# Graph attention score stage: key-plus-edge and value-plus-edge additions merged into one Vector instruction, with the node table reordered to value then key

A Trainium2 kernel in raw Bass, reviewed for correctness before it was run.

## The reference

~~~python
import numpy as np
import jax
import jax.numpy as jnp
def _softmax(x, axis=-1):
    return jax.nn.softmax(x, axis=axis)
def _gelu(x):
    return jax.nn.gelu(x, approximate=True)
def _silu(x):
    return jax.nn.silu(x)
def _sigmoid(x):
    return jax.nn.sigmoid(x)
def _layernorm(x, axis=-1, eps=1e-05):
    m = jnp.mean(x, axis=axis, keepdims=True)
    v = jnp.var(x, axis=axis, keepdims=True)
    return (x - m) / jnp.sqrt(v + eps)
def _scatter_add(tgt, idx, src, axis=0):
    return tgt.at[idx].add(src)
def _segment_sum(src, seg, n):
    return jax.ops.segment_sum(src, seg, n)
kernel_name = 'mk_gnn_ffn_d1_gnn_r8_88466e'
def setup_inputs(seed: int=0):
    np.random.seed(seed)
    _w = jnp.asarray
    def _rec_inputs():
        import jax
        import jax.numpy as jnp
        _gk = jax.random.key(seed)
        x = -8.776e-05 + 1 * jax.random.normal(jax.random.fold_in(_gk, 1), (6250, 256), jnp.float32)
        _s = jax.random.randint(jax.random.fold_in(_gk, 2), (50000,), 0, 6250, jnp.int32)
        _d = jax.random.randint(jax.random.fold_in(_gk, 3), (50000,), 0, 6250, jnp.int32)
        _loop = jnp.arange(6250, dtype=jnp.int32)
        src = jnp.concatenate([_s, _d, _loop])
        dst = jnp.concatenate([_d, _s, _loop])
        _o = jnp.argsort(dst, stable=True)
        src = src[_o]
        dst = dst[_o]
        edge_attr_256 = 2.93046e-05 + 1.00006 * jax.random.normal(jax.random.fold_in(_gk, 11), (106250, 256), jnp.float32)
        return (x, src, dst, edge_attr_256)
    x, src, dst, edge_attr_256 = _rec_inputs()
    def _L0_gnn_setup():
        import jax, jax.numpy as jnp
        import numpy as np
        N, E, D = (2500, 40000, 256)
        H, C = (8, 32)
        key = jax.random.key(seed)
        ks = jax.random.split(key, 12)
        s = 1.0 / np.sqrt(D)
        return {'x': jax.random.normal(ks[0], (N, D), jnp.float32), 'edge_index': jax.random.randint(ks[1], (2, E), 0, N, jnp.int64), 'edge_attr': jax.random.normal(ks[2], (E, D), jnp.float32), 'Wq': jax.random.normal(ks[3], (D, H * C), jnp.float32) * s, 'bq': jnp.zeros((H * C,), jnp.float32), 'Wk': jax.random.normal(ks[4], (D, H * C), jnp.float32) * s, 'bk': jnp.zeros((H * C,), jnp.float32), 'Wv': jax.random.normal(ks[5], (D, H * C), jnp.float32) * s, 'bv': jnp.zeros((H * C,), jnp.float32), 'We': jax.random.normal(ks[6], (D, H * C), jnp.float32) * s, 'Ws': jax.random.normal(ks[7], (D, H * C), jnp.float32) * s, 'bs': jnp.zeros((H * C,), jnp.float32)}
    _L0_gnn_all = _L0_gnn_setup()
    _L0_gnn_in = {k: v for k, v in _L0_gnn_all.items() if k in ('Wq', 'bq', 'Wk', 'bk', 'Wv', 'bv', 'We', 'Ws', 'bs')}
    del _L0_gnn_all
    def _L0_ffn_setup():
        import jax, jax.numpy as jnp
        import numpy as np
        D_MODEL = 256
        EXPERT_DIM = 512
        NUM_EXPERTS = 8
        TOP_K = 2
        SEQ_LEN = 256
        BATCH = 2
        key = jax.random.key(seed)
        ks = jax.random.split(key, 8)
        s = 0.02
        x = jax.random.normal(ks[0], (SEQ_LEN, BATCH, D_MODEL), dtype=jnp.float32)
        Wg = jax.random.normal(ks[1], (D_MODEL, NUM_EXPERTS), dtype=jnp.float32) * s
        bg = jax.random.normal(ks[2], (NUM_EXPERTS,), dtype=jnp.float32) * s
        bias = jnp.zeros((NUM_EXPERTS,), dtype=jnp.float32)
        W1 = jax.random.normal(ks[3], (NUM_EXPERTS, D_MODEL, EXPERT_DIM), dtype=jnp.float32) * s
        b1 = jax.random.normal(ks[4], (NUM_EXPERTS, EXPERT_DIM), dtype=jnp.float32) * s
        W2 = jax.random.normal(ks[5], (NUM_EXPERTS, EXPERT_DIM, D_MODEL), dtype=jnp.float32) * s
        b2 = jax.random.normal(ks[6], (NUM_EXPERTS, D_MODEL), dtype=jnp.float32) * s
        return {'x': x, 'Wg': Wg, 'bg': bg, 'bias': bias, 'W1': W1, 'b1': b1, 'W2': W2, 'b2': b2}
    _L0_ffn_all = _L0_ffn_setup()
    _L0_ffn_in = {k: v for k, v in _L0_ffn_all.items() if k in ('Wg', 'bg', 'bias', 'W1', 'b1', 'W2', 'b2')}
    del _L0_ffn_all
    return {'x': x, 'src': src, 'dst': dst, 'edge_attr_256': edge_attr_256, 'L0_gnn_Wq': _L0_gnn_in['Wq'], 'L0_gnn_bq': _L0_gnn_in['bq'], 'L0_gnn_Wk': _L0_gnn_in['Wk'], 'L0_gnn_bk': _L0_gnn_in['bk'], 'L0_gnn_Wv': _L0_gnn_in['Wv'], 'L0_gnn_bv': _L0_gnn_in['bv'], 'L0_gnn_We': _L0_gnn_in['We'], 'L0_gnn_Ws': _L0_gnn_in['Ws'], 'L0_gnn_bs': _L0_gnn_in['bs'], 'L0_ffn_Wg': _L0_ffn_in['Wg'], 'L0_ffn_bg': _L0_ffn_in['bg'], 'L0_ffn_bias': _L0_ffn_in['bias'], 'L0_ffn_W1': _L0_ffn_in['W1'], 'L0_ffn_b1': _L0_ffn_in['b1'], 'L0_ffn_W2': _L0_ffn_in['W2'], 'L0_ffn_b2': _L0_ffn_in['b2']}
def reference(x, src, dst, edge_attr_256, L0_gnn_Wq, L0_gnn_bq, L0_gnn_Wk, L0_gnn_bk, L0_gnn_Wv, L0_gnn_bv, L0_gnn_We, L0_gnn_Ws, L0_gnn_bs, L0_ffn_Wg, L0_ffn_bg, L0_ffn_bias, L0_ffn_W1, L0_ffn_b1, L0_ffn_W2, L0_ffn_b2):
    import jax
    import jax.numpy as jnp
    def _L0_gnn_ref(x, edge_index, edge_attr, Wq, bq, Wk, bk, Wv, bv, We, Ws, bs):
        import jax, jax.numpy as jnp
        import numpy as np
        N, E, D = (2500, 40000, 256)
        H, C = (8, 32)
        n = x.shape[0]
        src, dst = (edge_index[0], edge_index[1])
        q = (x @ Wq + bq).reshape(n, H, C)
        k = (x @ Wk + bk).reshape(n, H, C)
        v = (x @ Wv + bv).reshape(n, H, C)
        e = (edge_attr @ We).reshape(-1, H, C)
        kj = k[src] + e
        alpha = jnp.einsum('ehc,ehc->eh', q[dst], kj) / jnp.sqrt(jnp.float32(C))
        amax = jax.ops.segment_max(alpha, dst, num_segments=n)
        ea = jnp.exp(alpha - amax[dst])
        denom = jax.ops.segment_sum(ea, dst, num_segments=n)
        alpha = ea / (denom[dst] + 1e-16)
        msg = (v[src] + e) * alpha[:, :, None]
        out = jax.ops.segment_sum(msg, dst, num_segments=n)
        out = out.reshape(n, H * C) + (x @ Ws + bs)
        return out
    def _L0_ffn_ref(x, Wg, bg, bias, W1, b1, W2, b2):
        import jax, jax.numpy as jnp
        import numpy as np
        D_MODEL = 256
        EXPERT_DIM = 512
        NUM_EXPERTS = 8
        TOP_K = 2
        SEQ_LEN = 256
        BATCH = 2
        x_flat = x.reshape(-1, D_MODEL)
        gate_logits = x_flat @ Wg + bg + bias
        topk_vals, topk_idx = jax.lax.top_k(gate_logits, TOP_K)
        topk_w = jax.nn.softmax(topk_vals, axis=-1)
        combine = (jax.nn.one_hot(topk_idx, NUM_EXPERTS, dtype=x.dtype) * topk_w[..., None]).sum(axis=1)
        h = jax.nn.relu(jnp.einsum('td,edh->teh', x_flat, W1) + b1)
        y = jnp.einsum('teh,ehd->ted', h, W2) + b2
        out = jnp.einsum('ted,te->td', y, combine)
        return out.reshape(x.shape)
    edge_index = jnp.stack([src, dst])
    x = x + _L0_gnn_ref(_layernorm(x, axis=-1), edge_index, edge_attr_256, L0_gnn_Wq, L0_gnn_bq, L0_gnn_Wk, L0_gnn_bk, L0_gnn_Wv, L0_gnn_bv, L0_gnn_We, L0_gnn_Ws, L0_gnn_bs)
    x = x + _L0_ffn_ref(_layernorm(x, axis=-1)[None], L0_ffn_Wg, L0_ffn_bg, L0_ffn_bias, L0_ffn_W1, L0_ffn_b1, L0_ffn_W2, L0_ffn_b2)[0]
    return x
_drawn_inputs = setup_inputs
def setup_inputs(seed=0):
    import zlib
    import numpy as np
    out = dict(_drawn_inputs(seed))
    spreads = {'L0_gnn_bq': (0.0, 0.1),
     'L0_gnn_bk': (0.0, 2.0),
     'L0_gnn_bv': (0.0, 0.1),
     'L0_gnn_bs': (0.0, 0.1),
     'L0_ffn_bias': (0.0, 0.27)}
    factors = {'L0_ffn_bg': 6.558, 'L0_ffn_b1': 21.366, 'L0_ffn_b2': 6.105}
    for name, (base, spread) in spreads.items():
        noise = np.random.default_rng([zlib.crc32(name.encode()), seed]).standard_normal(out[name].shape)
        drawn = base * np.exp(spread * noise) if base else spread * noise
        out[name] = jnp.asarray(drawn.astype(out[name].dtype))
    for name, factor in factors.items():
        out[name] = (out[name] * factor).astype(out[name].dtype)
    return out
~~~

## The kernel before

This version passed the check below.

Parts that the change does not touch are left out, as marked.

~~~python
from contextlib import ExitStack
import concourse.bass as bass
from concourse import mybir
F32 = mybir.dt.float32
I32 = mybir.dt.int32
ALU = mybir.AluOpType
ACT = mybir.ActivationFunctionType
AX_X = mybir.AxisListType.X
P = 128
H = 8
CH = 16
BIG = 2.0 ** 100
PAD_DST = 1 << 20
LN_EPS = 1e-5
N_KV = 4
N_A = 4
N_W = 4
TOP = 2
def ceil_div(a, b):
    return -(-a // b)
def gnn_ffn(nc, x, src, dst, edge_attr, Wq, bq, Wk, bk, Wv, bv, We, Ws, bs, Wg, bg, gbias, W1, b1, W2, b2, out):
    N, D = x.shape
    E = edge_attr.shape[0]
    C = D // H
    KD = D // P
    NT = ceil_div(N, P)
    ET = ceil_div(E, P)
    NTAIL = N - (NT - 1) * P
    ETAIL = E - (ET - 1) * P
    NR = NT * P
    NCH = ceil_div(NT + ET - 1, CH)
    NCH += 1 - NCH % 2
    IT = NCH * CH
    IB = ceil_div(IT, P)
    RB = ceil_div(ET, P)
    SCALE = float(C) ** -0.5
    CP = C + 1
    UW = H * CP
    NE, _, F = W1.shape
    KF = F // P
    NB = (NR * TOP + NE * (P - 1)) // P
    assert D == 2 * P and H * C == D and 0 < ETAIL < P and NT < P
    with ExitStack() as ctx:
        def sb(name, shape, dt=F32, c=ctx):
            return c.enter_context(nc.sbuf_tensor(name, shape, dt))
        def sem(name, c=ctx):
            return c.enter_context(nc.semaphore(name))
        def counters(c, **credits):
            sems = {n: sem(n, c) for n in credits}
            def at(name, i):
                return i + (credits[name] + 1)
            def grant(eng, *names):
                for n in names:
                    eng.sem_inc(sems[n], credits[n])
            return sems, at, grant
        def layernorm_stats(dve, over_tiles, s, rows, stat, mv, vp, sd, r, rstd):
            v = nc.vector
            r0, r1, r2, r3 = r
            def stats(j, par):
                v.bn_stats(flat(stat[:, :, :])[:, bass.ds(j * 6, 6)], rows[:, bass.ds(j * D, D)]).then_inc(s["stat_ready"], 1)
            def then(ins, count):
                ins.then_inc(s["ln_step"], 1)
# ... lines 63 to 70 left out
            then(v.reciprocal(r0[:, :], sd[:, :]), 1)
            then(v.tensor_tensor(r1[:, :], r0[:, :], r0[:, :], ALU.mult), 2)
            then(v.tensor_tensor(r2[:, :], r1[:, :], vp[:, :], ALU.mult), 3)
            then(v.tensor_scalar(r3[:, :], r2[:, :], -0.5, 1.5, ALU.mult, ALU.add), 4)
            then(v.tensor_tensor(rstd[:, :], r0[:, :], r3[:, :], ALU.mult), 5)
            dve.sem_inc(s["dve_pace"], 1)
        def dram(name, shape, dt=F32):
            return nc.dram_tensor(name, shape, dt, kind="Internal").ap()
        src_rows = dram("src_rows", (ET, P), I32)
        sel_rows = dram("sel_rows", (ET, P), I32)
        run_rows = dram("run_rows", (ET, P), I32)
        run_table = dram("run_table", (IT, H, P))
        kv_table = dram("kv_table", (NR, 2 * D))
        skip_table = dram("skip_table", (NR, D))
        sorted_x = dram("sorted_x", (NB * P, D))
        sorted_y = dram("sorted_y", (NB * P, D))
        ident = sb("ident", [P, P])
        ones = sb("ones", [P, P])
        iota_free = sb("iota_free", [P, P])
        iota_part = sb("iota_part", [P, 1])
        src_idx = sb("src_idx", [P, IT], I32)
        dst_loc = sb("dst_loc", [P, IT])
        mask = sb("mask", [P, IT])
        item_node_tile = sb("item_node_tile", [1, IT], I32)
        item_row = sb("item_row", [1, IT], I32)
# ... lines 96 to 101 left out
        q_sb = sb("q_sb", [P, NT + 1, D])
        acc = sb("acc", [P, NT + 1, UW])
        def flat(ap):
            return ap.rearrange("p j d -> p (j d)")
# ... lines 106 to 111 left out
        with ExitStack() as c1:
            def sb1(name, shape, dt=F32):
                return sb(name, shape, dt, c1)
            def ps1(name, shape):
                return c1.enter_context(nc.psum_tensor(name, shape, F32))
# ... lines 117 to 170 left out
            IH = IT // 2
            assert IH <= 512
            def rows_in(b, total=IT):
                return min(P, total - b * P)
            block = c1.enter_context(nc.Block())
            @block.sync
            def _(sp):
                with nc.allow_non_contiguous_dma(reason="the short tail row of the edge lists"):
                    nb = full // P
                    if nb:
                        sp.dma_start(dst_sb[:, 0:nb, :], dst[0:nb * P * P].rearrange("(b p e) -> p b e", p=P, e=P)).then_inc(dst_loaded, 16)
                    sp.dma_start(dst_sb[0:full - nb * P, nb, :],
                                 dst[nb * P * P:full * P].rearrange("(p e) -> p e", e=P)).then_inc(dst_loaded, 16)
                    sp.dma_start(last_dst[:, :], dst[full * P - 1:full * P].rearrange("(t e) -> t e", t=1)).then_inc(last_loaded, 16)
                for i, w in enumerate((Wq, Wk, Wv, Ws)):
                    sp.dma_start(w4[:, :, i * D:(i + 1) * D], w.rearrange("(k p) n -> p k n", p=P)).then_inc(proj_loaded, 16)
                for i, b in enumerate((bq, bk, bv, bs)):
                    sp.dma_start(b4[:, i * D:(i + 1) * D],
                                 b.rearrange("(o n) -> o n", o=1).to_broadcast([P, D])).then_inc(proj_loaded, 16)
                sp.dma_start(x_sb[:, 0:NT - 1, :], x[0:(NT - 1) * P, :].rearrange("(j p) d -> p j d", p=P)).then_inc(proj_loaded, 16)
                sp.wait_ge(tail_zeroed, 1)
                sp.dma_start(x_sb[0:NTAIL, NT - 1, :], x[(NT - 1) * P:N, :]).then_inc(proj_loaded, 16)
                with nc.allow_non_contiguous_dma(reason="the short tail row of the edge lists"):
                    sp.wait_ge(pads_set, 3)
                    for rows, edges in ((src_rows, src), (sel_rows, dst), (run_rows, dst)):
                        sp.dma_start(rows[0:full, :], edges[0:full * P].rearrange("(t e) -> t e", e=P)).then_inc(rows_written, 16)
                        sp.dma_start(rows[full:ET, pad:P], edges[full * P:E].rearrange("(t e) -> t e", t=1)).then_inc(rows_written, 16)
                    sp.dma_start(src_rows[full:ET, 0:pad], pad_src[0:1, 0:pad]).then_inc(rows_written, 16)
                    sp.dma_start(sel_rows[full:ET, 0:pad], pad_dst[0:1, 0:pad]).then_inc(rows_written, 16)
# ... lines 200 to 202 left out
                    for b in range(IB):
                        n = rows_in(b)
                        sp.dma_start(run_table[b * P:b * P + n, :, :],
                                     run_f[0:n, b:b + 1, :].to_broadcast([n, H, P])).then_inc(run_written, 16)
                    sp.wait_ge(run_written, 16 * IB)
            @block.gpsimd
            def _(pool):
                nc.gpsimd.memset(pad_src[:, :], 0).then_inc(pads_set, 1)
                nc.gpsimd.memset(pad_dst[:, :], PAD_DST).then_inc(pads_set, 1)
                pool.wait_ge(last_loaded, 16)
                nc.gpsimd.tensor_copy(pad_run[:, :], last_dst[:, :].to_broadcast([1, P])).then_inc(pads_set, 1)
                nc.gpsimd.iota(if_i[:, :], [[1, P]], base=0, channel_multiplier=0).then_inc(iotas, 1)
                nc.gpsimd.iota(pp_i[:, :], [[1, 1]], base=0, channel_multiplier=1).then_inc(iotas, 1)
# ... lines 216 to 220 left out
                for rows, got, got_sem in ((run_rows, run_g, gathered[0]), (src_rows, src_g, gathered[1]),
                                           (sel_rows, sel_g, gathered[2])):
                    for b in range(IB):
                        n = rows_in(b)
                        nc.gpsimd.indirect_dma_start(
                            out=got[0:n, b, :], out_offset=None, in_=rows,
                            in_offset=bass.IndirectOffsetOnAxis(ap=t_idx[0:n, b:b + 1], axis=0)).then_inc(got_sem, 16)
            @block.vector
            def _(dve):
# ... lines 230 to 249 left out
                then(v.tensor_copy(lasts[0:full - nb * P, nb:nb + 1], dst_sb[0:full - nb * P, nb, P - 1:P]))
                then(v.tensor_tensor(below[:, :, :], lasts[:, None, :].to_broadcast([P, NT, RB]),
                                     thr[:, :, None].to_broadcast([P, NT, RB]), ALU.is_lt))
                v.tensor_reduce(below_n[:, :], below[:, :, :], AX_X, ALU.add).then_inc(below_ready, 1)
                dve.wait_ge(step_summed, 1)
# ... lines 255 to 279 left out
                v.tensor_copy(item_row[:, :], r_rep[0:1, :])
                for k, (got, flt) in enumerate(((run_g, run_f), (src_g, src_f), (sel_g, sel_f))):
                    dve.wait_ge(gathered[k], 16 * IB)
                    scale = BIG if k == 0 else 1.0
# ... lines 284 to 318 left out
        with ExitStack() as c2:
            def sb2(name, shape, dt=F32):
                return sb(name, shape, dt, c2)
            def ps2(name, shape):
                return c2.enter_context(nc.psum_tensor(name, shape, F32))
# ... lines 324 to 333 left out
            xnT = [sb2(f"xnT{i}", [P, D]) for i in range(2)]
            kv_out = [sb2(f"kv_out{i}", [P, 2 * D]) for i in range(2)]
            skip_out = [sb2(f"skip_out{i}", [P, D]) for i in range(2)]
            ps_t = [ps2(f"ps_t{i}", [P, 512]) for i in range(2)]
            ps_p = [ps2(f"ps_p{i}", [P, 1024]) for i in range(2)]
            s, at, grant = counters(c2, stat_ready=0, aggregated=0, ln_step=0, var_ready=0, sd_ready=0, xn_ready=0, xn_turned=2,
                                    xnT_ready=2, projected=2, q_out=2, kv_out_ready=2, skip_half=2, skip_out_ready=0,
                                    stored0=16, stored1=16, dve_pace=0)
            stored = [s["stored0"], s["stored1"]]
            block = c2.enter_context(nc.Block())
            def over_tiles(eng, emit):
                with eng.Fori(0, NT // 2) as g:
                    emit(g * 2, 0)
                    emit(g * 2 + 1, 1)
                if NT % 2:
                    emit(NT - 1, 0)
            @block.sync
            def _(sp):
                def store(j, par):
                    sp.wait_ge(s["kv_out_ready"], at("kv_out_ready", j))
                    sp.dma_start(kv_table[bass.ds(j * P, P), :], kv_out[par][:, :]).then_inc(stored[par], 16)
                    sp.wait_ge(s["skip_out_ready"], at("skip_out_ready", j))
                    sp.dma_start(skip_table[bass.ds(j * P, P), :], skip_out[par][:, :]).then_inc(stored[par], 16)
                over_tiles(sp, store)
                sp.wait_ge(stored[0], 16 + 32 * ceil_div(NT, 2))
                sp.wait_ge(stored[1], 16 + 32 * (NT // 2))
            @block.scalar
            def _(act):
                grant(act, "xnT_ready")
                act.wait_ge(s["var_ready"], 1)
                nc.scalar.activation(sd[:, :], vp[:, :], ACT.Sqrt).then_inc(s["sd_ready"], 1)
                def tile(j, par):
                    act.wait_ge(s["xn_turned"], at("xn_turned", j))
# ... lines 367 to 370 left out
            def _(pe):
                grant(pe, "xn_turned", "projected")
                pe.wait_ge(proj_loaded, 16 * 10)
                def turn(j, par):
# ... lines 375 to 400 left out
            def _(dve):
                v = nc.vector
                grant(dve, "q_out", "kv_out_ready", "skip_half", "stored0", "stored1")
                v.memset(q_sb[:, NT, :], 0.0)
                dve.wait_ge(proj_loaded, 16 * 10)
                dve.sem_inc(s["dve_pace"], 1)
                layernorm_stats(dve, over_tiles, s, flat(x_sb[:, :, :]), stat, mv, vp, sd, (r0, r1, r2, r3), rstd)
                def normalise(j, par):
                    dve.wait_ge(s["xn_turned"], at("xn_turned", j - 2))
                    v.tensor_scalar(xn[par][:, :], flat(x_sb[:, :, :])[:, bass.ds(j * D, D)], flat(mv[:, :, :])[:, bass.ds(j * 2, 1)],
                                    rstd[:, bass.ds(j, 1)], ALU.subtract, ALU.mult).then_inc(s["xn_ready"], 1)
                def evacuate(j, par):
                    dve.wait_ge(stored[par], (j - par) * 16 + 16)
                    dve.wait_ge(s["projected"], at("projected", j))
                    v.tensor_tensor(kv_out[par][:, :], ps_p[par][:, D:3 * D], b4[:, D:3 * D], ALU.add).then_inc(s["kv_out_ready"], 1)
                    v.tensor_tensor(skip_out[par][:, :], ps_p[par][:, 3 * D:4 * D], b4[:, 3 * D:4 * D], ALU.add).then_inc(s["skip_half"], 1)
                    v.tensor_tensor(flat(q_sb[:, :, :])[:, bass.ds(j * D, D)], ps_p[par][:, 0:D], b4[:, 0:D], ALU.add).then_inc(s["q_out"], 1)
                    dve.wait_ge(s["skip_half"], at("skip_half", j))
                    v.tensor_tensor(skip_out[par][:, :], skip_out[par][:, :], flat(x_sb[:, :, :])[:, bass.ds(j * D, D)],
                                    ALU.add).then_inc(s["skip_out_ready"], 1)
                normalise(0, 0)
# ... lines 422 to 430 left out
                    evacuate(j, j % 2)
        c_w4.close()
        with ExitStack() as c3:
            def sb3(name, shape, dt=F32):
                return sb(name, shape, dt, c3)
            def ps3(name, shape):
                return c3.enter_context(nc.psum_tensor(name, shape, F32))
            KW = 2 * P + H
            we_sb = sb3("we_sb", [P, KD, D])
            a_ring = sb3("a_ring", [P, N_A, D])
            kv_ring = sb3("kv_ring", [P, N_KV, 2 * D])
            aT = [sb3(f"aT{i}", [P, D + P]) for i in range(2)]
            kq = [sb3(f"kq{i}", [P, D]) for i in range(2)]
            kqq = [sb3(f"kqq{i}", [P, D]) for i in range(2)]
            ve = sb3("ve", [P, 2, CH, UW])
            sel = sb3("sel", [P, 2, CH, P])
            alpha = [sb3(f"alpha{i}", [P, P]) for i in range(2)]
            w_ring = sb3("w_ring", [P, N_W, UW])
            idx_c = sb3("idx_c", [P, 2, CH], I32)
            apart = [sb3(f"apart{i}", [P, P]) for i in range(2)]
            run_c = [sb3(f"run_c{i}", [P, P]) for i in range(2)]
            ea = [sb3(f"ea{i}", [P, P]) for i in range(2)]
            head_i = sb3("head_i", [P, 1], I32)
            head_m = sb3("head_m", [P, 1], I32)
            pp8_i = sb3("pp8_i", [P, 1], I32)
            head = sb3("head", [P, 1])
            part8 = sb3("part8", [P, 1])
# ... lines 458 to 479 left out
            unpick = sb3("unpick", [P, 1])
            carry = sb3("carry", [P, H])
            carry_d = sb3("carry_d", [P, H])
            carry_e = sb3("carry_e", [P, H])
            factor = sb3("factor", [P, H])
            ps_t = [ps3(f"ps_t3{i}", [P, 512]) for i in range(2)]
            ps_e = [ps3(f"ps_e{i}", [P, 512]) for i in range(2)]
            ps_u = [ps3(f"ps_u{i}", [P, 512]) for i in range(2)]
            ps_ak = ps3("ps_ak", [P, 512])
            ps_rx = ps3("ps_rx", [P, 512])
            ps_a, ps_k = ps_ak[:, 0:P], ps_ak[:, P:P + KW]
            ps_r, ps_x, ps_f = ps_rx[:, 0:KW], ps_rx[:, KW:KW + P], ps_rx[:, KW + P:KW + P + H]
            s, at, grant = counters(c3, a_turned=N_A, aT_ready=2, e_ready=2, ke_added=0, ve_added=N_KV, kq_ready=2,
                                    alpha_ready=0, apart_ready=0, sel_ready=0, weighted=2 * CH, summed=2 * CH, acc_added=2,
                                    idx_copied=0, am_ready=0, am_turned=0, keyed=0, r_ready=0,
                                    max_spread=0, f_ready=0, shifted_ready=0, shifted_turned=1, ea_ready=0, rescaled=2,
                                    carry_ready=0, carry_exp=0, softmax_done=2,
                                    const_loaded=0, iotas=0, setup=0, sm_step=0,
                                    act_pace=0, pool_pace=0, softmax_pace=0)
            a_loaded = [sem(f"a_loaded{i}", c3) for i in range(N_A)]
            kv_loaded = [sem(f"kv_loaded{i}", c3) for i in range(N_KV)]
            run_loaded = [sem(f"run_loaded{i}", c3) for i in range(2)]
            block = c3.enter_context(nc.Block())
            FIRST_WEIGH = 11
            LAG = dict(weigh=FIRST_WEIGH + N_KV,
# ... lines 505 to 507 left out
            def plan(scores=True, softmax=True, new=True, old=True, parts={}, what=None):
# ... lines 509 to 519 left out
                return out
            def by_head(ap, width):
                return ap.rearrange("p (h c) -> p h c", c=width)
            def over_chunks(eng, emit, **kw):
# ... lines 524 to 534 left out
            def _(sp):
                sp.dma_start(we_sb[:, :, :], We.rearrange("(k p) n -> p k n", p=P)).then_inc(s["const_loaded"], 16)
                def load(c, par, steps):
                    for kind, i, back in steps:
                        if kind != "score":
                            continue
                        if i == 0:
                            sp.wait_ge(s["softmax_done"], at("softmax_done", c - 2))
                            sp.dma_start(run_c[par][:, :],
                                         run_table[bass.ds(c * CH, CH), :, :].rearrange("i h e -> (i h) e")).then_inc(run_loaded[par], 16)
                        row = sp.value_load(item_row[0:1, bass.ds(c * CH + i, 1)], min_val=0, max_val=E - P)
                        sp.wait_ge(s["a_turned"], at("a_turned", c * CH + (i - N_A)))
                        sp.dma_start(a_ring[:, i % N_A, :], edge_attr[bass.ds(row, P), :]).then_inc(a_loaded[i % N_A], 16)
                over_chunks(sp, load)
            @block.gpsimd
            def _(pool):
                g = nc.gpsimd
                grant(pool, "weighted")
                g.iota(pp8_i[:, :], [[1, 1]], base=0, channel_multiplier=H).then_inc(s["iotas"], 1)
                g.iota(head_i[:, :], [[1, 1]], base=0, channel_multiplier=1).then_inc(s["iotas"], 1)
                def gather(c, par, i):
                    if i == 0:
                        g.tensor_copy(idx_c[:, par, :], src_idx[:, bass.ds(c * CH, CH)]).then_inc(s["idx_copied"], 1)
                        pool.wait_ge(s["idx_copied"], at("idx_copied", c))
                        pool.sem_inc(s["pool_pace"], 1)
                    pool.wait_ge(s["ve_added"], at("ve_added", c * CH + (i - N_KV)))
                    pool.sem_inc(s["pool_pace"], 1)
                    g.indirect_dma_start(out=kv_ring[:, i % N_KV, :], out_offset=None, in_=kv_table,
                                         in_offset=bass.IndirectOffsetOnAxis(ap=idx_c[:, par, i:i + 1], axis=0)
                                         ).then_inc(kv_loaded[i % N_KV], 16)
                def weigh(c, par, i):
                    m = c * CH + i
                    if i == 0:
                        pool.wait_ge(s["ea_ready"], at("ea_ready", c))
                        pool.sem_inc(s["pool_pace"], 1)
                    pool.wait_ge(s["summed"], at("summed", m - N_W))
                    g.tensor_tensor(by_head(w_ring[:, i % N_W, :], CP), by_head(ve[:, par, i, :], CP),
                                    ea[par][:, i * H:(i + 1) * H][:, :, None].to_broadcast([P, H, CP]),
                                    ALU.mult).then_inc(s["weighted"], 1)
                def emit(c, par, steps):
                    held = None
                    for kind, i, back in steps + [("end", 0, 0)]:
                        if kind == "weigh":
                            weigh(c - back, (par + back) % 2, i)
                        if held is not None:
                            gather(c, par, held)
                        held = i if kind == "score" else None
                over_chunks(pool, emit, what="weigh")
            @block.scalar
            def _(act):
                grant(act, "aT_ready")
                def select(c, par, i):
                    act.wait_ge(s["summed"], at("summed", c * CH + (i - 2 * CH)))
                    act.sem_inc(s["act_pace"], 1)
                    nc.scalar.activation(apart[i % 2][:, :], iota_free[:, :], ACT.Abs, scale=-1.0,
                                         bias=dst_loc[:, bass.ds(c * CH + i, 1)]).then_inc(s["apart_ready"], 1)
                    act.wait_ge(s["apart_ready"], at("apart_ready", c * CH + i))
                    act.sem_inc(s["act_pace"], 1)
                    nc.scalar.activation(sel[:, par, i, :], apart[i % 2][:, :], ACT.Relu, scale=-1.0,
                                         bias=1.0).then_inc(s["sel_ready"], 1)
                AHEAD = 2
                def emit(c, par, steps):
                    for kind, i, back in steps:
                        if kind == "score":
                            if isinstance(c, int) and c == 0 and i == 0:
                                for k in range(AHEAD):
                                    select(c, par, k)
                            act.wait_ge(s["a_turned"], at("a_turned", c * CH + i))
                            act.wait_ge(s["e_ready"], at("e_ready", c * CH + (i - 2)))
                            nc.scalar.copy(aT[i % 2][:, :], ps_t[i % 2][:, 0:D + P]).then_inc(s["aT_ready"], 1)
                            if i + AHEAD < CH:
                                select(c, par, i + AHEAD)
# ... lines 607 to 620 left out
            def _(pe):
                t = nc.tensor
                grant(pe, "a_turned", "e_ready", "summed", "shifted_turned")
                pe.wait_ge(s["const_loaded"], 16)
                def turn(c, par, i):
                    pe.wait_ge(a_loaded[i % N_A], c * (16 * CH // N_A) + 16 * (i // N_A + 1))
                    pe.wait_ge(s["sel_ready"], at("sel_ready", c * CH + i))
                    pe.wait_ge(s["aT_ready"], at("aT_ready", c * CH + (i - 2)))
                    for k in range(KD):
                        t.transpose(ps_t[i % 2][:, k * P:(k + 1) * P], a_ring[:, i % N_A, k * P:(k + 1) * P], ident[:, :])
                    t.transpose(ps_t[i % 2][:, D:D + P], sel[:, par, i, :], ident[:, :]).then_inc(s["a_turned"], 1)
                def node_tile_of(c, i):
                    return pe.value_load(item_node_tile[0:1, bass.ds(c * CH + i, 1)], min_val=0, max_val=NT)
                def project(c, i, n):
                    pe.wait_ge(s["aT_ready"], at("aT_ready", c * CH + i))
                    pe.wait_ge(s["ve_added"], at("ve_added", c * CH + (i - 2)))
                    pe.wait_ge(s["kq_ready"], at("kq_ready", c * CH + (i - 2)))
                    for k in range(KD):
                        t.matmul(ps_e[i % 2][:, 0:D], aT[i % 2][:, k * P:(k + 1) * P], we_sb[:, k, :], start=(k == 0), stop=(k == KD - 1))
                    t.matmul(ps_e[i % 2][:, D:2 * D], aT[i % 2][:, D:D + P], flat(q_sb[:, :, :])[:, bass.ds(n * D, D)],
                             start=True, stop=True).then_inc(s["e_ready"], 1)
                def emit(c, par, steps):
                    n = node_tile_of(c, 0) if steps[0][0] == "score" else None
                    for kind, i, back in steps:
# ... lines 645 to 667 left out
                        elif kind == "sum":
                            m = (c - back) * CH + i
                            pe.wait_ge(s["weighted"], at("weighted", m))
                            pe.wait_ge(s["acc_added"], at("acc_added", m - 2))
                            t.matmul(ps_u[i % 2][:, 0:UW], sel[:, (par + back) % 2, i, :], w_ring[:, i % N_W, :],
                                     start=True, stop=True).then_inc(s["summed"], 1)
                over_chunks(pe, emit, what="sum", parts={3: "keys", 6: "maxima", 11: "turn_scores"})
            @block.vector
            def _(dve):
                v = nc.vector
                grant(dve, "ve_added", "kq_ready", "acc_added", "rescaled", "softmax_done")
                v.memset(acc[:, :, :], 0.0).then_inc(s["setup"], 1)
                v.memset(ve[:, :, :, :], 1.0).then_inc(s["setup"], 1)
                v.memset(resets[:, :], 0.0).then_inc(s["setup"], 1)
                v.memset(max_prev[:, :], -BIG).then_inc(s["setup"], 1)
                v.memset(key_prev[:, :], -1.0).then_inc(s["setup"], 1)
                dve.wait_ge(s["iotas"], 2)
                v.tensor_scalar(head_m[:, :], head_i[:, :], H - 1, None, ALU.bitwise_and).then_inc(s["setup"], 1)
                v.tensor_copy(part8[:, :], pp8_i[:, :]).then_inc(s["setup"], 1)
                dve.wait_ge(s["setup"], 7)
                v.tensor_copy(head[:, :], head_m[:, :]).then_inc(s["setup"], 1)
                dve.wait_ge(s["setup"], 8)
                def reduce(c, par, i):
                    dve.wait_ge(s["kq_ready"], at("kq_ready", c * CH + i))
                    v.tensor_reduce(alpha[par][:, i * H:(i + 1) * H], by_head(kqq[i % 2][:, :], C), AX_X,
                                    ALU.add).then_inc(s["alpha_ready"], 1)
                def score(c, par, i, meanwhile):
                    e = ps_e[i % 2][:, 0:D]
                    kv = kv_ring[:, i % N_KV, :]
                    dve.wait_ge(s["e_ready"], at("e_ready", c * CH + i))
                    dve.wait_ge(kv_loaded[i % N_KV], c * (16 * CH // N_KV) + 16 * (i // N_KV + 1))
                    v.tensor_tensor(kq[i % 2][:, :], kv[:, 0:D], e, ALU.add).then_inc(s["ke_added"], 1)
                    v.tensor_tensor(by_head(ve[:, par, i, :], CP)[:, :, 0:C], by_head(kv[:, D:2 * D], C), by_head(e, C),
                                    ALU.add).then_inc(s["ve_added"], 1)
                    meanwhile()
                    if i:
                        reduce(c, par, i - 1)
                    dve.wait_ge(s["ke_added"], at("ke_added", c * CH + i))
                    v.tensor_tensor(kqq[i % 2][:, :], kq[i % 2][:, :], ps_e[i % 2][:, D:2 * D], ALU.mult).then_inc(s["kq_ready"], 1)
                    if i == CH - 1:
                        reduce(c, par, i)
                SM = dict(mask=2, keys=2, runs=3, scan=2, spread=2, not_key=2, own_max=5, run_max=2, own_off=4, shift=4, carry=0, factor=1)
                SM_BEFORE = {k: sum(list(SM.values())[:j]) for j, k in enumerate(SM)}
                SM_ALL = sum(SM.values())
                def softmax(c, par, part):
                    n = [0]
                    def step(ins):
                        n[0] += 1
                        ins.then_inc(s["sm_step"], 1)
                    def settle():
                        dve.wait_ge(s["sm_step"], (c - 1) * SM_ALL + (SM_BEFORE[part] + n[0]))
                    run = run_c[1 - par]
                    if part == "mask":
                        dve.wait_ge(s["alpha_ready"], at("alpha_ready", c * CH - 1))
                        v.scalar_tensor_tensor(out=by_head(am[:, :], H), in0=by_head(alpha[1 - par][:, :], H), scalar=SCALE,
                                               in1=mask[:, bass.ds((c - 1) * CH, CH)][:, :, None].to_broadcast([P, CH, H]),
                                               op0=ALU.mult, op1=ALU.add).then_inc(s["am_ready"], 1)
                        dve.wait_ge(run_loaded[1 - par], (c - (2 - par)) * 8 + 16)
# ... lines 726 to 765 left out
                    elif part == "own_off":
                        step(v.scalar_tensor_tensor(out=scan_b[:, :], in0=off_first[:, :], scalar=max_f[:, 0:1], in1=scan_b[:, :],
                                                    op0=ALU.add, op1=ALU.max))
                        step(v.tensor_tensor(same[:, :], keys2[:, 0:1], keys2[:, 1:2], ALU.is_equal))
                        step(v.tensor_scalar(node_key[:, :], chunk_tile[:, bass.ds(c - 1, 1)], float(P * H), part8[:, 0:1],
                                             ALU.mult, ALU.add))
                        settle()
# ... lines 773 to 791 left out
                def rescale(c, n):
                    a = by_head(flat(acc[:, :, :])[:, bass.ds(n * UW, UW)], CP)
                    dve.wait_ge(s["sm_step"], (c + 1) * SM_ALL)
                    dve.wait_ge(s["acc_added"], at("acc_added", c * CH - 1))
                    v.tensor_tensor(a, a, factor[:, :, None].to_broadcast([P, H, CP]), ALU.mult).then_inc(s["rescaled"], 1)
                    dve.wait_ge(s["rescaled"], at("rescaled", c))
                    dve.sem_inc(s["softmax_pace"], 1)
                def node_tile_of(c, i):
                    return dve.value_load(item_node_tile[0:1, bass.ds(c * CH + i, 1)], min_val=0, max_val=NT)
                def add(c, i, n):
# ... lines 802 to 804 left out
                    dve.wait_ge(s["acc_added"], at("acc_added", m - 1))
                    v.tensor_tensor(a, a, ps_u[i % 2][:, 0:UW], ALU.add).then_inc(s["acc_added"], 1)
                def emit(c, par, steps):
                    adds = [(b, k) for kind, k, b in steps if kind == "add"]
# ... lines 809 to 832 left out
        with ExitStack() as c4:
# ... lines 834 to 840 left out
            SG = 4
# ... lines 842 to 855 left out
            ps_t = [c4.enter_context(nc.psum_tensor(f"ps_t4{i}", [P, 512], F32)) for i in range(2)]
            ps_g = [c4.enter_context(nc.psum_tensor(f"ps_g4{i}", [P, 512], F32)) for i in range(2)]
# ... lines 858 to 868 left out
            ZR = 5
            NZ = ceil_div(NB, ZR)
            @block.sync
            def _(sp):
                sp.dma_start(wg_sb[:, :, :], Wg.rearrange("(k p) n -> p k n", p=P)).then_inc(s["loaded"], 16)
                sp.dma_start(bg_sb[:, :], bg.rearrange("(o n) -> o n", o=1).to_broadcast([P, NE])).then_inc(s["loaded"], 16)
                sp.dma_start(gb_sb[:, :], gbias.rearrange("(o n) -> o n", o=1).to_broadcast([P, NE])).then_inc(s["loaded"], 16)
                for g, j in enumerate(range(0, NT, SG)):
                    n = min(SG, NT - j)
# ... lines 878 to 894 left out
            def _(act):
# ... lines 896 to 898 left out
                def tile(j, par):
                    act.wait_ge(s["xn_ready"], at("xn_ready", j))
                    nc.scalar.copy(flat(xn2[:, :, :])[:, bass.ds(j * UW, D)], xnc[par][:, :]).then_inc(s["xn_kept"], 1)
                    act.wait_ge(s["xn_turned"], at("xn_turned", j))
                    act.wait_ge(s["gated"], at("gated", j - 2))
# ... lines 904 to 933 left out
            def _(dve):
# ... lines 935 to 941 left out
                x1_heads = flat(x1[:, :, :]).rearrange("p (n c) -> p n c", c=C)
                v.tensor_scalar(den[:, :], heads[:, :, C:CP].rearrange("p n c -> p (n c)"), 1e-16, None, ALU.add).then_inc(s["den_step"], 1)
                dve.wait_ge(s["den_step"], 1)
                v.reciprocal(inv[:, :], den[:, :]).then_inc(s["den_step"], 1)
# ... lines 946 to 957 left out
                def node_tile(j, par):
                    dve.wait_ge(s["xn_turned"], at("xn_turned", j - 2))
                    dve.wait_ge(s["xn_kept"], at("xn_kept", j - 2))
                    v.tensor_scalar(xnc[par][:, :], flat(x1[:, :, :])[:, bass.ds(j * D, D)], flat(mv[:, :, :])[:, bass.ds(j * 2, 1)],
                                    rstd[:, bass.ds(j, 1)], ALU.subtract, ALU.mult).then_inc(s["xn_ready"], 1)
                def gate(j, par):
                    dve.wait_ge(s["gated"], at("gated", j))
# ... lines 965 to 977 left out
        with ExitStack() as c5:
# ... lines 979 to 1003 left out
            ps_pre = c5.enter_context(nc.psum_tensor("ps_pre", [P, 512], F32))
            ps_tot = c5.enter_context(nc.psum_tensor("ps_tot", [P, 512], F32))
# ... lines 1006 to 1093 left out
        with ExitStack() as c7:
# ... lines 1095 to 1105 left out
            ps_t = [c7.enter_context(nc.psum_tensor(f"ps_t7{i}", [P, 512], F32)) for i in range(2)]
            ps_h = [c7.enter_context(nc.psum_tensor(f"ps_h7{i}", [P, 512], F32)) for i in range(2)]
            ps_ht = [c7.enter_context(nc.psum_tensor(f"ps_ht7{i}", [P, 512], F32)) for i in range(2)]
            ps_y = [c7.enter_context(nc.psum_tensor(f"ps_y7{i}", [P, 512], F32)) for i in range(2)]
# ... lines 1110 to 1129 left out
            def _(sp):
                def load(b, par):
                    sp.wait_ge(s["x_turned"], at("x_turned", b - 2))
                    sp.dma_start(t_in[par][:, :], sorted_x[bass.ds(b * P, P), :]).then_inc(x_loaded[par], 16)
                load(0, 0)
                load(1, 1)
                sp.dma_start(b1_sb[:, :], b1.rearrange("(o e) f -> o (e f)", o=1).to_broadcast([P, NE * F])).then_inc(s["loaded"], 16)
                sp.dma_start(b2_sb[:, :], b2.rearrange("(o e) f -> o (e f)", o=1).to_broadcast([P, NE * D])).then_inc(s["loaded"], 16)
                with sp.Fori(0, (NB - 2) // 2) as g:
                    load(g * 2 + 2, 0)
# ... lines 1140 to 1143 left out
            def _(act):
# ... lines 1145 to 1149 left out
                def emit(b, par):
# ... lines 1151 to 1160 left out
                    if live(b - 2):
                        act.wait_ge(s["y_ready"], at("y_ready", b - 2))
                        act.dma_start(sorted_y[bass.ds((b - 2) * P, P), :], y[par][:, :]).then_inc(y_stored[par], 16)
                over_blocks(act, emit)
                act.wait_ge(y_stored[0], 16 + 16 * ceil_div(NB, 2))
# ... lines 1166 to 1233 left out
        with ExitStack() as c8:
            NG = 4
# ... lines 1236 to 1271 left out
_INS = ["x", "src", "dst", "edge_attr_256", "L0_gnn_Wq", "L0_gnn_bq", "L0_gnn_Wk", "L0_gnn_bk", "L0_gnn_Wv", "L0_gnn_bv",
        "L0_gnn_We", "L0_gnn_Ws", "L0_gnn_bs", "L0_ffn_Wg", "L0_ffn_bg", "L0_ffn_bias", "L0_ffn_W1", "L0_ffn_b1",
        "L0_ffn_W2", "L0_ffn_b2"]
def kernel(**inputs):
# ... lines 1276 to 1281 left out
    for name in _INS:
        a = _np.ascontiguousarray(inputs[name])
        arrays[f"in_{name}"] = a
        args.append(nc.dram_tensor(f"in_{name}", a.shape, _mybir.dt.from_np(a.dtype), kind="ExternalInput").ap())
    n, d = inputs["x"].shape
    args.append(nc.dram_tensor("out_0", (n, d), F32, kind="ExternalOutput").ap())
# ... lines 1288 to 1291 left out
~~~

## The change

For each work item, the Vector engine added the edge projection to the gathered keys and to the gathered values in two separate instructions. The new version does both in one `tensor_tensor`. The node table now holds values before keys. One buffer, `ve_ke`, holds 32 value slots and two key slots, so a single strided output pattern reaches one slot of each kind. The separate `kq` buffers and the `ke_added` semaphore go away, and the key-times-query product waits on `ve_added` instead.

~~~diff
--- before.py
+++ after.py
@@ -79,9 +79,9 @@
         src_rows = dram("src_rows", (ET, P), I32)
         sel_rows = dram("sel_rows", (ET, P), I32)
         run_rows = dram("run_rows", (ET, P), I32)
         run_table = dram("run_table", (IT, H, P))
-        kv_table = dram("kv_table", (NR, 2 * D))
+        vk_table = dram("vk_table", (NR, 2 * D))
         skip_table = dram("skip_table", (NR, D))
         sorted_x = dram("sorted_x", (NB * P, D))
         sorted_y = dram("sorted_y", (NB * P, D))
         ident = sb("ident", [P, P])
@@ -181,11 +181,11 @@
                         sp.dma_start(dst_sb[:, 0:nb, :], dst[0:nb * P * P].rearrange("(b p e) -> p b e", p=P, e=P)).then_inc(dst_loaded, 16)
                     sp.dma_start(dst_sb[0:full - nb * P, nb, :],
                                  dst[nb * P * P:full * P].rearrange("(p e) -> p e", e=P)).then_inc(dst_loaded, 16)
                     sp.dma_start(last_dst[:, :], dst[full * P - 1:full * P].rearrange("(t e) -> t e", t=1)).then_inc(last_loaded, 16)
-                for i, w in enumerate((Wq, Wk, Wv, Ws)):
+                for i, w in enumerate((Wq, Wv, Wk, Ws)):
                     sp.dma_start(w4[:, :, i * D:(i + 1) * D], w.rearrange("(k p) n -> p k n", p=P)).then_inc(proj_loaded, 16)
-                for i, b in enumerate((bq, bk, bv, bs)):
+                for i, b in enumerate((bq, bv, bk, bs)):
                     sp.dma_start(b4[:, i * D:(i + 1) * D],
                                  b.rearrange("(o n) -> o n", o=1).to_broadcast([P, D])).then_inc(proj_loaded, 16)
                 sp.dma_start(x_sb[:, 0:NT - 1, :], x[0:(NT - 1) * P, :].rearrange("(j p) d -> p j d", p=P)).then_inc(proj_loaded, 16)
                 sp.wait_ge(tail_zeroed, 1)
@@ -350,9 +350,9 @@
             @block.sync
             def _(sp):
                 def store(j, par):
                     sp.wait_ge(s["kv_out_ready"], at("kv_out_ready", j))
-                    sp.dma_start(kv_table[bass.ds(j * P, P), :], kv_out[par][:, :]).then_inc(stored[par], 16)
+                    sp.dma_start(vk_table[bass.ds(j * P, P), :], kv_out[par][:, :]).then_inc(stored[par], 16)
                     sp.wait_ge(s["skip_out_ready"], at("skip_out_ready", j))
                     sp.dma_start(skip_table[bass.ds(j * P, P), :], skip_out[par][:, :]).then_inc(stored[par], 16)
                 over_tiles(sp, store)
                 sp.wait_ge(stored[0], 16 + 32 * ceil_div(NT, 2))
@@ -439,11 +439,10 @@
             we_sb = sb3("we_sb", [P, KD, D])
             a_ring = sb3("a_ring", [P, N_A, D])
             kv_ring = sb3("kv_ring", [P, N_KV, 2 * D])
             aT = [sb3(f"aT{i}", [P, D + P]) for i in range(2)]
-            kq = [sb3(f"kq{i}", [P, D]) for i in range(2)]
             kqq = [sb3(f"kqq{i}", [P, D]) for i in range(2)]
-            ve = sb3("ve", [P, 2, CH, UW])
+            ve_ke = sb3("ve_ke", [P, 2 * CH + 2, UW])
             sel = sb3("sel", [P, 2, CH, P])
             alpha = [sb3(f"alpha{i}", [P, P]) for i in range(2)]
             w_ring = sb3("w_ring", [P, N_W, UW])
             idx_c = sb3("idx_c", [P, 2, CH], I32)
@@ -488,9 +487,9 @@
             ps_ak = ps3("ps_ak", [P, 512])
             ps_rx = ps3("ps_rx", [P, 512])
             ps_a, ps_k = ps_ak[:, 0:P], ps_ak[:, P:P + KW]
             ps_r, ps_x, ps_f = ps_rx[:, 0:KW], ps_rx[:, KW:KW + P], ps_rx[:, KW + P:KW + P + H]
-            s, at, grant = counters(c3, a_turned=N_A, aT_ready=2, e_ready=2, ke_added=0, ve_added=N_KV, kq_ready=2,
+            s, at, grant = counters(c3, a_turned=N_A, aT_ready=2, e_ready=2, ve_added=N_KV, kq_ready=2,
                                     alpha_ready=0, apart_ready=0, sel_ready=0, weighted=2 * CH, summed=2 * CH, acc_added=2,
                                     idx_copied=0, am_ready=0, am_turned=0, keyed=0, r_ready=0,
                                     max_spread=0, f_ready=0, shifted_ready=0, shifted_turned=1, ea_ready=0, rescaled=2,
                                     carry_ready=0, carry_exp=0, softmax_done=2,
@@ -558,18 +557,18 @@
                         pool.wait_ge(s["idx_copied"], at("idx_copied", c))
                         pool.sem_inc(s["pool_pace"], 1)
                     pool.wait_ge(s["ve_added"], at("ve_added", c * CH + (i - N_KV)))
                     pool.sem_inc(s["pool_pace"], 1)
-                    g.indirect_dma_start(out=kv_ring[:, i % N_KV, :], out_offset=None, in_=kv_table,
+                    g.indirect_dma_start(out=kv_ring[:, i % N_KV, :], out_offset=None, in_=vk_table,
                                          in_offset=bass.IndirectOffsetOnAxis(ap=idx_c[:, par, i:i + 1], axis=0)
                                          ).then_inc(kv_loaded[i % N_KV], 16)
                 def weigh(c, par, i):
                     m = c * CH + i
                     if i == 0:
                         pool.wait_ge(s["ea_ready"], at("ea_ready", c))
                         pool.sem_inc(s["pool_pace"], 1)
                     pool.wait_ge(s["summed"], at("summed", m - N_W))
-                    g.tensor_tensor(by_head(w_ring[:, i % N_W, :], CP), by_head(ve[:, par, i, :], CP),
+                    g.tensor_tensor(by_head(w_ring[:, i % N_W, :], CP), by_head(ve_ke[:, par * CH + i, :], CP),
                                     ea[par][:, i * H:(i + 1) * H][:, :, None].to_broadcast([P, H, CP]),
                                     ALU.mult).then_inc(s["weighted"], 1)
                 def emit(c, par, steps):
                     held = None
@@ -676,9 +675,9 @@
             def _(dve):
                 v = nc.vector
                 grant(dve, "ve_added", "kq_ready", "acc_added", "rescaled", "softmax_done")
                 v.memset(acc[:, :, :], 0.0).then_inc(s["setup"], 1)
-                v.memset(ve[:, :, :, :], 1.0).then_inc(s["setup"], 1)
+                v.memset(ve_ke[:, :, :], 1.0).then_inc(s["setup"], 1)
                 v.memset(resets[:, :], 0.0).then_inc(s["setup"], 1)
                 v.memset(max_prev[:, :], -BIG).then_inc(s["setup"], 1)
                 v.memset(key_prev[:, :], -1.0).then_inc(s["setup"], 1)
                 dve.wait_ge(s["iotas"], 2)
@@ -695,16 +694,18 @@
                     e = ps_e[i % 2][:, 0:D]
                     kv = kv_ring[:, i % N_KV, :]
                     dve.wait_ge(s["e_ready"], at("e_ready", c * CH + i))
                     dve.wait_ge(kv_loaded[i % N_KV], c * (16 * CH // N_KV) + 16 * (i // N_KV + 1))
-                    v.tensor_tensor(kq[i % 2][:, :], kv[:, 0:D], e, ALU.add).then_inc(s["ke_added"], 1)
-                    v.tensor_tensor(by_head(ve[:, par, i, :], CP)[:, :, 0:C], by_head(kv[:, D:2 * D], C), by_head(e, C),
-                                    ALU.add).then_inc(s["ve_added"], 1)
+                    to, ke = par * CH + i, 2 * CH + i % 2
+                    both = ve_ke[:, to:ke + 1:ke - to, :].rearrange("p t (h c) -> p t h c", c=CP)[:, :, :, 0:C]
+                    v.tensor_tensor(both, kv.rearrange("p (t h c) -> p t h c", t=2, c=C),
+                                    by_head(e, C)[:, None, :, :].to_broadcast([P, 2, H, C]), ALU.add).then_inc(s["ve_added"], 1)
                     meanwhile()
                     if i:
                         reduce(c, par, i - 1)
-                    dve.wait_ge(s["ke_added"], at("ke_added", c * CH + i))
-                    v.tensor_tensor(kqq[i % 2][:, :], kq[i % 2][:, :], ps_e[i % 2][:, D:2 * D], ALU.mult).then_inc(s["kq_ready"], 1)
+                    dve.wait_ge(s["ve_added"], at("ve_added", c * CH + i))
+                    v.tensor_tensor(by_head(kqq[i % 2][:, :], C), by_head(ve_ke[:, ke, :], CP)[:, :, 0:C],
+                                    by_head(ps_e[i % 2][:, D:2 * D], C), ALU.mult).then_inc(s["kq_ready"], 1)
                     if i == CH - 1:
                         reduce(c, par, i)
                 SM = dict(mask=2, keys=2, runs=3, scan=2, spread=2, not_key=2, own_max=5, run_max=2, own_off=4, shift=4, carry=0, factor=1)
                 SM_BEFORE = {k: sum(list(SM.values())[:j]) for j, k in enumerate(SM)}
~~~

## The check

The check is the build for the chip, then a run in the instruction-level simulator with its race detector on. The run must end, and the outputs must be finite and agree with the reference within bounds. The ways it can end:

A. it passes
B. a data race: two accesses to the same memory (SBUF, PSUM or DRAM) that nothing orders, a PSUM bank conflict among them
C. a semaphore race: a wait that different increments can meet, or an increment or clear that is not ordered with a wait and can change what the wait sees
D. deadlock or hang: instructions wait on each other for ever, whether the build finds the cycle, the simulator stops, or the run times out
E. NaN or inf turns up in an output or on the way
F. wrong values: finite, but they differ from the reference by more than the check allows
G. a read of memory that was never written or still holds another tile's data, or an access out of bounds
H. the build refuses the kernel: no space, an operand or instruction that the hardware rules do not allow, or a check of the builder such as low-precision accumulation
I. the chip stops the program with an error

## The review, before the run

**Column order.** Weights and biases are both loaded as q, v, k, s. `kv_out` still takes `ps_p[par][:, D:3 * D]` plus `b4[:, D:3 * D]`, so a table row is now [v | k]. Query and skip keep columns 0:D and 3D:4D. In the add, `kv.rearrange("p (t h c) -> p t h c", t=2, c=C)` gives v at t=0 and k at t=1. The output has slot `to` at t=0 and slot `ke` at t=1, so the pairing is right.

**The strided output.** `to = par * CH + i` runs 0..31 and `ke` is 32 or 33.
- The step `ke - to` is 32 at par 0, i 0 and falls to 2 at par 1, i 15 (31 to 33). It is never zero or negative.
- The slice `to:ke + 1:ke - to` names exactly two slots, and its largest stop is 34, the size of the dimension.
- The free pattern is t (2), h (8, step 33), c (32, step 1): three free dimensions. The Trainium skill's page on DVE scalar operands describes this instruction as taking three 3-D patterns, so it just fits.
- The largest step is 32 × 264 = 8448 elements, inside the 16-bit field.
- All operands have shape [128, 2, 8, 32]. Only `e` comes from PSUM, and its step-0 broadcast is a read.

**Race on `ve_ke`.** The write spans a wide address range while GpSimd reads slots of the previous chunk in between. The bytes are disjoint, so only a detector working on bounding ranges would object. The existing `w4[:, :, i * D:(i + 1) * D]` loads interleave in the same way with no wait between them, and that version passed.

**Value slot reuse.** Rewriting slot (par, i) two chunks later needs the old `weigh` to be done. The chain is `e_ready`, `aT_ready`, `a_turned`, `sel_ready`, then the select's wait on `summed` at `i - 2 * CH`, then `weighted`. The change leaves every link in place.

**Key slot reuse.** Slot 32 + i%2 is written at i, read by the product at i and written again at i+2. `reduce(c, par, i)` waits on `kq_ready` of i before the write at i+2 is issued. `project` also waits on `kq_ready` at i-2 before `e_ready` of i can rise.

**Read after write.** The product waits on `at("ve_added", c * CH + i)`, which is c·16+i+5. The grant adds 4 and the add of item i brings the count to exactly that. Only the Vector engine increments this semaphore, in order, and the wait is on its own earlier instruction, so no cycle appears.

**`kv_ring` and `ps_e`.** GpSimd regathers a slot after `ve_added` of i-4. One instruction now reads both halves, so that count still covers the whole slot. PE rewrites `ps_e` after `ve_added` and `kq_ready` of i-2, which covers both readers.

**Initialisation.** `v.memset(ve_ke[:, :, :], 1.0)` covers all 34 slots. The add writes only columns 0:C of each head, so the 1.0 that feeds the denominator survives. The setup count is still 7, then 8.

**GpSimd read.** `ve_ke[:, par * CH + i, :]` is the same slot as the old `ve[:, par, i, :]`. `ea_ready` orders it behind the chunk's scores.

**Space.** Two `kq` tiles (2048 bytes per partition) go and two slots of 264 floats (2112 bytes) arrive, a net 64 bytes. The visible tensors of this stage and the persistent ones come to about 199 KiB of roughly 208 KiB usable. Allocations that are not shown share the rest, so this cannot be closed exactly, though 64 bytes is little.

**Numerics.** The same fp32 additions and products run on the same values; only the grouping changes.

The least trusted place is the stepped slice with its three-dimensional output pattern, for builder support, together with the 64 extra bytes.

Chances: A 86, B 4, C 1, D 1, E 0.5, F 1.5, G 1, H 4.5, I 0.5.

Forecast: A

## The result

The version passed the check.

## Why

The version passed the build, the simulator and the race detector. The points below explain that from the code; the run itself does not isolate any one of them.

**Table order.** The weight loop `(Wq, Wv, Wk, Ws)` and the bias loop `(bq, bv, bk, bs)` changed together. The evacuation still takes `D:3 * D` from both `ps_p` and `b4`, so each row becomes value then key. The load count is still four weights, four biases and two `x` transfers, matching `16 * 10`. Changing only the weight loop would have given finite wrong values, because the drawn biases differ.

**Output pattern.** `ve_ke[:, to:ke + 1:ke - to, :]` names `to` in 0..31 and then `ke`, 32 or 33. The step runs from 32 down to 2, so it always selects two slots. The input split with `t=2` puts value first, and the output puts the value slot first. With the table left at key then value, the two would have been exchanged and the result finite but wrong.

**Ones column.** The memset sets all 34 slots to 1.0, and the add writes only `0:C` of each head. GpSimd still reads 1.0 in the last column, which becomes the denominator. Only the value slots need this: the product reads only `0:C` of a key slot.

**Read after write.** For item m the product waits for m+5. The grant gives 4, and the add of item m is increment m+1, so the total is m+5. A wait one lower could pass before that add was finished.

**Key slots.** Two slots alternate with `i % 2`. In program order, `reduce` for item i is issued during item i+1 (for item 15, at the end of item 15 itself) and waits on `kq_ready` of item i, before the add of item i+2. Items 14 and 15 are both reduced before the next chunk begins. With a single slot, the add of item i+1 within a chunk would be issued before that wait, so no `kq_ready` wait in the printed code would separate it from the product of item i.

**Value slots.** A slot returns after 32 items. The add waits on `e_ready`, which leads back through `aT_ready`, `a_turned` and `sel_ready` to a wait on `summed` of the item 32 earlier, and that sum waited on `weighted`. GpSimd has then finished reading the slot.

**Rings and PSUM.** One instruction now reads both halves of a `kv_ring` slot, so `ve_added` still frees it whole. `project` waits on both `ve_added` and `kq_ready` of item i-2 before rewriting `ps_e`. The sum has only one PSUM input, `e`, as the Trainium skill's PSUM page requires of VectorE.

**What is not settled.** While GpSimd reads slots of the previous chunk, the strided write can span them in address range without touching their bytes. The pass is consistent with a detector that compares exact bytes, but how it compares is not shown. The remaining SBUF margin is not shown either; the build shows only that the extra 64 bytes per partition fit. No run with a part left out is shown, so each slip above is reasoning, not run.

## On a chip

The pass does not show whether the merged instruction is faster, nor how a chip runs its output of three free dimensions; nothing shown measures either. By the Trainium skill's PSUM page, an overlap between engines in the same bank and 32-partition quadrant is an error on the chip, so the `e_ready`, `ve_added` and `kq_ready` order around `ps_e` must hold there too. That order rests on the code and the simulator run.

## The review in hindsight

The forecast was right. The deciding steps were the pairing of table order with slot order, the exact count of m+5 for the product's wait, and the reuse chains for key and value slots. Each was closed from printed lines of the code.

There is one small overreach. The review says the page on DVE scalar operands "describes this instruction as taking three 3-D patterns". That page names the layout `s3s3d3_tt` and does not itself tie it to `tensor_tensor`, so the fit with three free dimensions was partly inference. The build's acceptance now supports it.

The argument by analogy with the interleaved `w4` loads was reasonable but not proof about the detector. Those are several DMA writes from one queue, while here two engines work on one tensor. The review kept some probability on B and H, which matches what could not be closed from the code.

## What to carry to other kernels

When two instructions are merged, check that every wait on a removed semaphore has a replacement that counts to the same event, grant included. When a table's column order changes, follow it through every producer and consumer, biases as well as weights. When one strided pattern reaches two kinds of slot, work out the step at both ends of its range, and prove reuse separately for each kind, since they may be freed by different waits.
